# A change to a kernel

A Trainium2 kernel in raw Bass. Each change is traced through the code before it is run; then its result is given, and at the end why.

## The inputs

From the reference program:

~~~python
kernel_name = 'mk_decoder_postln_d2_seqx_r8_6c9b68'
~~~

The reference program's inputs, by name, type and shape:

~~~text
x: float32 [64, 128, 128]
fside_BxSxS_0: float32 [64, 128, 128]
ctx_1024: float32 [64, 120, 128]
L0_attn_wq: float32 [128, 1024]
L0_attn_wk: float32 [128, 1024]
L0_attn_wv: float32 [128, 1024]
L0_attn_wo: float32 [1024, 128]
L0_attn_q_norm_w: float32 [1024]
L0_attn_k_norm_w: float32 [1024]
L0_xattn_Wq: float32 [128, 128]
L0_xattn_bq: float32 [128]
L0_xattn_Wk: float32 [128, 128]
L0_xattn_bk: float32 [128]
L0_xattn_Wv: float32 [128, 128]
L0_xattn_bv: float32 [128]
L0_xattn_Wp: float32 [128, 128]
L0_xattn_bp: float32 [128]
L0_ffn_gate_w: float32 [128, 8]
L0_ffn_ew1: float32 [8, 128, 256]
L0_ffn_ew2: float32 [8, 128, 256]
L0_ffn_ew3: float32 [8, 256, 128]
L0_ffn_sw1: float32 [128, 256]
L0_ffn_sw2: float32 [128, 256]
L0_ffn_sw3: float32 [256, 128]
L1_attn_w_qkv: float32 [128, 384]
L1_attn_w_out: float32 [128, 128]
L1_xattn_Wq: float32 [128, 512]
L1_xattn_Wk: float32 [128, 512]
L1_xattn_Wv: float32 [128, 512]
L1_xattn_Wo: float32 [512, 128]
L1_xattn_bo: float32 [128]
L1_ffn_w_gate: float32 [512, 128]
L1_ffn_w_up: float32 [512, 128]
L1_ffn_w_down: float32 [128, 512]
~~~

## The kernel

This version passes the check below. Parts that the changes do not touch are left out, as marked.

~~~python
from contextlib import ExitStack
import numpy as np
# ... lines 3 to 8 stand in the diff
ACT = mybir.ActivationFunctionType
AX = mybir.AxisListType
P = 128
CTX = 120
WH = 8
NH = 16
HD = P // NH
# ... lines 16 to 18 left out
LN_EPS = 1e-5
RMS_EPS = 1e-6
# ... lines 21 to 26 stand in the diff
        self.slot, self.ring, self.count = r % ring, ring, count
    def __add__(self, k):
# ... lines 29 to 37 left out
    def done(self, per=1, part=None):
        return self.p * (self.ring * per) + (self.slot * per + (per if part is None else part))
    def landed(self):
        return self.p * 16 + 16
def need(eng, sem, value):
    if not isinstance(value, int) or value > 0:
        eng.wait_ge(sem, value)
# ... lines 45 to 54 left out
class Core:
# ... lines 56 to 59 left out
    def sb(self, name, shape, dtype=F32, ctx=None):
        count = int(np.prod(shape[1:]))
        if ctx is None or count >= 64 or dtype == U32:
            return (ctx or self.ctx).enter_context(self.nc.sbuf_tensor(name, shape, dtype))
        part = self.small[:, self.taken:self.taken + count]
        self.taken += count
        return part if len(shape) == 2 else part.rearrange("p (a b) -> p a b", a=shape[1])
    def sem(self, name):
        self.signals.append(self.holder.enter_context(self.nc.semaphore(name)))
        return self.signals[-1]
# ... lines 70 to 72 left out
    def passed(self, last=False):
        self.stale_holder.close()
        self.stale, self.stale_holder, self.signals, self.holder = self.signals, self.holder, [], ExitStack()
        if last:
            with self.nc.Block() as block:
                @block.gpsimd
# ... lines 79 to 85 stand in the diff
    K.W = [K.T[:, 0:512], K.T[:, 512:1024]] + [K.ctx.enter_context(K.nc.psum_tensor(f"psW{i}", [P, 512], F32))[:] for i in (2, 3)]
# ... lines 87 to 105 stand in the diff
    K.xb = K.sb("xb", [P, 2])
    K.rowb = K.sb("rowb", [P, 3, P])
    K.rw = K.sb("rw", [P, 6, P])
    K.gate = K.sb("gate", [P, EXPERTS])
    K.e1 = K.sb("e1", [P, EXPERTS + 1, HID])
    K.e2 = K.sb("e2", [P, EXPERTS + 1, HID])
    K.e3 = K.sb("e3", [P, EXPERTS + 1, 2, P])
    K.tg = K.sb("tg", [P, INNER], BF16)
    K.tu = K.sb("tu", [P, INNER], BF16)
# ... lines 115 to 120 stand in the diff
        wT = K.sb("wT", [P, 3, WH * P], F32, ctx)
        wTs = K.sb("wTs", [P, WH * P], F32, ctx)
        wo = K.sb("wo", [P, WH, P], F32, ctx)
        qkw = K.sb("qkw", [P, 2, WH], F32, ctx)
# ... lines 125 to 131 left out
        with nc.Block() as block:
            @block.sync
            def _(sp):
# ... lines 135 to 142 left out
                sp.dma_start(K.alibi[:], D["c_alibi"]).then_inc(alibi_in, 16)
# ... lines 144 to 149 left out
            def _(pool):
# ... lines 151 to 154 left out
                pool.memset(K.blank[:], 0.0).then_inc(halved, 1)
# ... lines 156 to 186 left out
            def _(act):
                for n, dst in enumerate((K.Gram[:], K.Mself[:, 0:512], K.Mself[:, 512:1024], K.Nself[:, 0:512], K.Nself[:, 512:1024])):
                    act.wait_ge(pe_done, n + 1)
                    act.copy(dst, banks[n][:, 0:dst.shape[1]]).then_inc(taken, 1)
                act.wait_ge(taken, 5)
# ... lines 192 to 201 stand in the diff
        (K.quadmask[:], D["c_quadmask"]),
        (K.gate[:], D["L0_ffn_gate_w"]),
# ... lines 204 to 214 left out
def attend_window(K, D, tag, x_dram, out_dram, nseq):
    nc = K.nc
    ring = 4
    GROUPS, KEYS, PLACE = 4, 48, 64
# ... lines 219 to 226 left out
    K.taken = 0
    with ExitStack() as ctx:
        def sb(name, shape, dtype=F32):
            return K.sb(tag + name, shape, dtype, ctx)
        def sem(name):
            return K.sem(tag + name)
# ... lines 233 to 260 left out
        S_ps, Y_ps, pT_ps, out_ps = sem("S_ps"), sem("Y_ps"), sem("pT_ps"), sem("out_ps")
        xM_sb, Y_sb, exped = sem("xM_sb"), sem("Y_sb"), sem("exped")
        sT_sb, pT_sb, squared, scaled = sem("sT_sb"), sem("pT_sb"), sem("squared"), sem("scaled")
        biased, maxed, inverted, summed = sem("biased"), sem("maxed"), sem("inverted"), sem("summed")
        counted, meaned, normed = sem("counted"), sem("meaned"), sem("normed")
        rooted, eased, lnroot, weighed = sem("rooted"), sem("eased"), sem("lnroot"), sem("weighed")
        cleared, late_in = sem("cleared"), sem("late_in")
# ... lines 268 to 270 left out
        empty = K.slots.rearrange("(i b p) d -> i p b d", b=BLANKS, p=P)
# ... lines 272 to 274 left out
        with nc.Block() as block:
            @block.sync
            def _(sp):
                def step(c):
# ... lines 279 to 288 left out
                    if c.live and c.slot == 0:
                        sp.dma_start(empty[c.p], K.blank[:]).then_inc(K.emptied, 16)
# ... lines 291 to 296 left out
                    if l.live:
                        if not looped(l) and l.n == 0:
                            sp.wait_ge(cleared, CLEARED)
# ... lines 300 to 306 left out
                for dst, src in late[36:]:
                    sp.dma_start(dst, src, allow_slow_non_contiguous=True).then_inc(late_in, 16)
# ... lines 309 to 314 stand in the diff
            def _(pe):
                pe.wait_ge(cleared, CLEARED)
                def step(c):
# ... lines 318 to 334 left out
                    if g.live:
# ... lines 336 to 340 left out
                        pe.matmul(turns[:, 0:2 * P], xT[g.slot][:], K.Gram[:], start=True, stop=True).then_inc(gram_ps, 1)
                    if b.live:
# ... lines 343 to 345 left out
                        for h in range(WH):
                            for i in range(GROUPS):
# ... lines 348 to 351 left out
                                if h == WH - 1:
                                    last.then_inc(S_ps, 1)
# ... lines 354 to 366 left out
                    if t.live:
# ... lines 368 to 370 left out
                        for i in range(GROUPS):
                            for k in range(2):
                                rows = slice(PLACE * k, PLACE * k + KEYS)
# ... lines 374 to 381 left out
            def _(act):
# ... lines 383 to 392 left out
                def exps(e, some):
                    if e.live:
# ... lines 395 to 397 left out
                        for h in some:
                            last = act.activation(head(pr[e.slot], h), head(pr[e.slot], h), ACT.Exp,
                                                  bias=nmax[e.slot % 2][:, h:h + 1], accum_out=tot[e.slot][:, h:h + 1])
# ... lines 401 to 413 left out
            def _(dve):
                for i in range(ring):
                    dve.memset(sT[i][:, 0:BEFORE], 0.0).then_inc(cleared, 1)
                    dve.memset(pr[i][:, 0:WH * PLACE].rearrange("p (h k) -> p h k", k=PLACE)[:, :, KEYS:], 0.0).then_inc(cleared, 1)
                    for at in (0, PLACE):
                        dve.memset(near[i][at:at + BEFORE, 0, :], 0.0).then_inc(cleared, 1)
                def step(c):
# ... lines 421 to 433 left out
                    if n.live:
                        need(dve, lnroot, n.done())
                        need(dve, stored[n.slot], (n - 4).landed())
                        dve.tensor_scalar(xo[n.slot][:], y[n.slot % 2][:], mv[n.slot % 2][:, 0:1], rs[n.slot % 2][:, 0:1],
                                          ALU.subtract, ALU.mult).then_inc(normed, 1)
                    if g.live:
# ... lines 440 to 442 left out
                        for k in range(2):
                            need(dve, squared, g.done(2, 1) if k else (g - 1).done(2))
                            dve.tensor_tensor_reduce(out=junk[:], in0=turns[:, k * P:(k + 1) * P], in1=x[g.slot][:],
                                                     scale=spread[k], scalar=WH * P * spread[k] * RMS_EPS, op0=ALU.mult, op1=ALU.add,
# ... lines 447 to 504 left out
def attend_pairs(K, D, tag, x_dram, out_dram, nseq):
    nc = K.nc
    ring = 4
    J, DH = 4, 64
    gain = DH ** -0.5
    inner = J * P
    wq, wk, wv = (K.wide[:, n, :] for n in range(3))
    wo = K.wideo
    S0, S1 = K.S
    W0, W1, W2, W3 = K.W
    XR, ZR = 5, 9
    K.taken = 0
    with ExitStack() as ctx:
        def sb(name, shape, dtype=F32):
            return K.sb(tag + name, shape, dtype, ctx)
        def sem(name):
            return K.sem(tag + name)
# ... lines 522 to 524 left out
        qT = [sb(f"qT{i}", [P, inner]) for i in range(2)]
        kT = [sb(f"kT{i}", [P, J * CTX]) for i in range(2)]
# ... lines 527 to 559 left out
        in_ps, proj_ps, S_ps, pT_ps, O_ps, V_ps, out_ps = (sem(n) for n in (
            "in_ps", "proj_ps", "S_ps", "pT_ps", "O_ps", "V_ps", "out_ps"))
        xqT_ps, gu_ps, zqT_ps, fout_ps = (sem(n) for n in ("xqT_ps", "gu_ps", "zqT_ps", "fout_ps"))
        in_sb, qk_sb, O_sb, V_sb, xqT_sb, zqT_sb = (sem(n) for n in (
            "in_sb", "qk_sb", "O_sb", "V_sb", "xqT_sb", "zqT_sb"))
        pT_sb = [sem("pT_sb0"), sem("pT_sb1")]
        exped, tanhed, maxed, inverted, weighed = (sem(n) for n in (
# ... lines 567 to 573 left out
        cT = slice(P, P + CTX)
        turned_x = slice(2 * P, 3 * P)
        cols = lambda j: slice(j * P, (j + 1) * P)
        rows = lambda half: slice(DH * half, DH * half + DH)
        def place(j, half):
            return (4 * half + j) * P
        with nc.Block() as block:
# ... lines 581 to 691 left out
            def _(act):
                def exps(b, places):
# ... lines 694 to 699 left out
                    for i in places:
                        last = act.activation(pr[b.slot][:, i * P:i * P + CTX], S0[:, i * P:i * P + CTX], ACT.Exp,
                                              bias=nmax[b.slot % 2][:, i:i + 1], accum_out=tot[b.slot][:, i:i + 1])
# ... lines 703 to 875 left out
def attend_narrow(K, D, tag, x_dram, out_dram, nseq):
    nc = K.nc
    units, G, J = 2, 4, 4
    part_rows = K.results[0:3 * nseq * P, :].rearrange("(i p a) d -> i p a d", p=P, a=3)
    ring, uring, ucount = 4, 4 * units, nseq * units
    behind = 2
    K.taken = 0
# ... lines 883 to 888 left out
    with ExitStack() as ctx:
        def sb(name, shape, dtype=F32):
            return K.sb(tag + name, shape, dtype, ctx)
        def sem(name):
            return K.sem(tag + name)
        x = [sb(f"x{i}", [P, P]) for i in range(ring)]
        parts = [sb(f"parts{i}", [P, 3, P]) for i in range(ring)]
# ... lines 896 to 905 left out
        Qm = [sb(f"Qm{i}", [P, J * P]) for i in range(2)]
# ... lines 907 to 928 left out
        shared_ps, proj_ps, S_ps, pT_ps, O_ps, inv_ps = (sem(n) for n in (
# ... lines 930 to 932 left out
        exped, halves, spun_sb, maxed, inverted, spread = (sem(n) for n in (
            "exped", "halves", "spun_sb", "maxed", "inverted", "spread"))
        summed, counted, meaned, normed = (sem(n) for n in ("summed", "counted", "meaned", "normed"))
        cleared, masked, eased, lnroot = sem("cleared"), sem("masked"), sem("eased"), sem("lnroot")
        W = K.W
        span = (-4 * units, 2 * ring * units, (nseq - 3) // ring * ring * units, (nseq + behind + 2) * units)
        wq, wk, wv, wout = (K.rw[:, n, :] for n in (0, 1, 2, 5))
        rows = lambda g: slice(32 * g, 32 * g + 32)
        with nc.Block() as block:
# ... lines 942 to 1032 left out
            def _(act):
                def step(u):
# ... lines 1035 to 1040 left out
                    for n, (g, m) in enumerate(heads((u.slot - 1) % units)):
# ... lines 1042 to 1045 left out
                        if e.live:
                            cols = slice(n * P, (n + 1) * P)
                            at = G * m + g
                            last = act.activation(pr[e.slot % 4][:, cols], K.S[e.slot % 2][:, cols], ACT.Exp,
                                                  bias=nmax[e.slot % 4][:, n:n + 1], accum_out=tot[k.slot][:, at:at + 1])
# ... lines 1051 to 1054 left out
            def _(dve):
                for i in range(ring):
                    dve.memset(Vx[i][:], 0.0).then_inc(cleared, 1)
                dve.wait_ge(cleared, ring)
                def step(u):
# ... lines 1060 to 1113 left out
                    if u.live:
# ... lines 1115 to 1117 left out
                        dve.tensor_reduce(nmax[u.slot % 4][:], src, AX.X, ALU.max, negate=True).then_inc(maxed, 1)
# ... lines 1119 to 1122 left out
            def _(pool):
                K.clear(pool)
                def step(u):
                    j, i = u.slot % units, item(u)
                    b, q, l, k, o = i + 1, i + 3, i + 4, i + (-1), i + (-behind)
                    if j == 0:
                        if b.live:
# ... lines 1130 to 1135 left out
                            pool.tensor_tensor(Qm[s][:].rearrange("p (j q) -> p j q", j=J),
                                               qk[b.slot][:, 0:P].rearrange("p (j q) -> p j q", j=1).to_broadcast([P, J, P]),
                                               K.quadmask[:].rearrange("p (j q) -> p j q", q=1).to_broadcast([P, J, P]),
                                               ALU.mult).then_inc(masked, 1)
# ... lines 1140 to 1171 left out
                    if q.live:
                        pool.tensor_scalar(x[q.slot][:], whole[s][:], pmv[s][:, 0:1], prs[s][:, 0:1],
                                           ALU.subtract, ALU.mult).then_inc(pnormed, 1)
                    if o.live:
                        pool.tensor_scalar(xo[o.slot][:], y[z][:], mv[z][:, 0:1], rs[z][:, 0:1],
                                           ALU.subtract, ALU.mult).then_inc(normed, 1)
# ... lines 1178 to 1183 left out
def attend_keys_major(K, D, tag, x_dram, routed, nseq):
    nc = K.nc
    ring = 4
# ... lines 1187 to 1193 stand in the diff
    before = (6, 7, 5, 0, 1, 2, 3, 4)
    W0, W1 = K.W[2], K.W[3]
    K.taken = 0
    with ExitStack() as ctx:
        def sb(name, shape, dtype=F32):
            return K.sb(tag + name, shape, dtype, ctx)
        def sem(name):
            return K.sem(tag + name)
# ... lines 1202 to 1210 stand in the diff
        rest = [sb(f"rest{i}", [P, 2, G * J]) for i in range(2)]
        diag = [sb(f"diag{i}", [P, J * (P + 1)], BF16) for i in range(2)]
        NB = [sb(f"NB{i}", [P, J * P], BF16) for i in range(2)]
        onesb = sb("onesb", [P, P], BF16)
        gbq = sb("gbq", [P, 1])
# ... lines 1216 to 1225 left out
        rs = [sb(f"rs{i}", [P, 1]) for i in range(2)]
        xo = [sb(f"xo{i}", [P, P]) for i in range(ring)]
# ... lines 1228 to 1233 stand in the diff
        stored = [sem(f"stored{i}") for i in range(ring)]
        in_ps, proj_ps, S_ps, nb_ps, T_ps, ctx_ps, O_ps, Ot_ps, oT_ps, y_ps = (sem(n) for n in (
# ... lines 1236 to 1250 stand in the diff
        def put(dst, src, eng, bias):
            s = src.rearrange("p (g j d) -> p g j d", g=G, j=J)
            first, second = three(dst)[:, :, :, 0:HD], dst[:, :, 96:96 + HD]
            if bias is None:
# ... lines 1255 to 1262 left out
            return t, k, k // 2, mine, tuple(g ^ 2 for g in mine), 2 * (r // 2)
        with nc.Block() as block:
# ... lines 1265 to 1276 stand in the diff
                    z = c - 6
                    if z.live:
                        need(sp, turned_sb, z.done())
                        sp.dma_start(routed.xT[:, bass.ds(z.n, 1), :].rearrange("p a d -> p (a d)"),
                                     xoT[z.slot][:]).then_inc(xT_out[z.slot], 16)
                    if o.live:
# ... lines 1283 to 1292 stand in the diff
                    sp.wait_ge(xT_out[i], 16 * len(range(i, nseq, ring)))
            @block.tensor
            def _(pe):
                pe.wait_ge(cleared, ring)
                pe.wait_ge(ready, 2)
                def scores(c, r):
# ... lines 1299 to 1331 stand in the diff
                    need(pe, exped, t.done(2 * R, 4 * ck + 4))
                    if ck == 0:
                        need(pe, v_sb, t.done())
                        need(pe, put_ctx, t.done())
                        need(pe, scaled, (t - 1).done(2))
                    size = sizes[ck]
                    for j in range(J):
                        for g in range(G):
                            cols = slice(0, P) if j < 3 else slice(P, 2 * P)
                            last = pe.matmul(W1[rows(g), cols], Vx[t.slot][0:size, ck, g, 32 * j:32 * j + 32],
                                             PT[2 * ck + g // 2][0:size, 512 * (g % 2) + P * j:512 * (g % 2) + P * j + P],
                                             start=(ck == 0 and j == 0), stop=(ck == 1 and j == J - 1))
# ... lines 1344 to 1355 stand in the diff
                    if m.live:
                        need(pe, split, m.done(5))
# ... lines 1358 to 1364 left out
                    if a.live:
                        need(pe, x_in[a.slot], a.p * 32 + 32)
                        pe.transpose(W0[:, 0:P], x[a.slot][:], K.ident[:]).then_inc(in_ps, 1)
# ... lines 1368 to 1377 left out
                    if n.live:
                        need(pe, scaled, n.done(2))
                        pe.transpose(W0[:, 384:512], O[n.slot % 2][:], K.ident[:]).then_inc(oT_ps, 1)
# ... lines 1381 to 1383 left out
                    if o.live:
                        need(pe, O_sb, o.done())
                        pe.transpose(W1[:, 2 * P:3 * P], OT[o.slot % 2][:, 0:P], K.ident[:])
# ... lines 1387 to 1401 stand in the diff
            @block.scalar
            def _(act):
                act.wait_ge(ready, 2)
                def exps(c, r):
                    t, k, ck, _, _, _ = round_of(c, r)
                    if t.live:
                        need(act, O_ps if ck == 1 else ctx_ps, (t - 1).done(G))
                        for n in range(2):
                            need(act, T_ps, t.done(2 * R, 2 * k + 1 + n))
# ... lines 1411 to 1425 stand in the diff
                        need(act, in_ps, a.done())
                        if n.live:
# ... lines 1428 to 1430 left out
                        act.copy(xf[a.slot][:, 0:P], W0[:, 0:P]).then_inc(in_sb, 1)
# ... lines 1432 to 1439 left out
            def _(dve):
                for i in range(ring):
                    dve.memset(Vx[i][:], 0.0).then_inc(cleared, 1)
                dve.wait_ge(cleared, ring)
                for i in range(ring):
                    for ck in range(2):
                        dve.memset(three(Vx[i][:, ck])[:, :, :, HD:HD + 1], 1.0).then_inc(cleared, 1)
                        dve.memset(Vx[i][:, ck, :, 96 + HD:97 + HD], 1.0).then_inc(cleared, 1)
                dve.wait_ge(cleared, ring * 5)
                def maxima(c, r):
                    _, _, _, _, sg, j0 = round_of(c, r)
                    if c.live:
                        need(dve, split, (c - 2).done(5))
                        for n in range(2):
                            need(dve, S_ps, c.done(2 * R, 2 * r + n + 1))
                            src = S[turn[2 * r + n]].rearrange("p (j k) -> p j k", j=2)[:, :, 0:CTX + P]
# ... lines 1456 to 1462 stand in the diff
                        first = W1[:, 2 * P:3 * P].rearrange("p (g r) -> p g r", g=G)[:, :, 0:27].rearrange(
                            "p g (j a) -> p g j a", a=9)
                        second = W1[:, 3 * P:4 * P].rearrange("p (g r) -> p g r", g=G)
                        r = rec[n.slot % 2][:].rearrange("p (g j) -> p g j", g=G)
                        d = O[n.slot % 2][:].rearrange("p (g j d) -> p g j d", g=G, j=J)
                        dve.reciprocal(r[:, :, 0:3], first[:, :, :, HD]).then_inc(inverted, 1)
                        dve.reciprocal(r[:, :, 3], second[:, :, HD]).then_inc(inverted, 1)
                    if n.live:
                        need(dve, inverted, n.done(2))
                        dve.tensor_tensor(d[:, :, 0:3, :], first[:, :, :, 0:HD],
                                          r[:, :, 0:3].rearrange("p g (j a) -> p g j a", a=1).to_broadcast([P, G, 3, HD]),
                                          ALU.mult).then_inc(scaled, 1)
# ... lines 1475 to 1482 stand in the diff
                        need(dve, y_ps, w.done())
# ... lines 1484 to 1489 stand in the diff
                        dve.bn_stats(stats[w.slot % 2][:], y[w.slot % 2][:]).then_inc(counted, 1)
                    if w.live:
                        need(dve, counted, w.done())
                    if m.live:
                        need(dve, nb_ps, m.done())
                        dve.tensor_copy(NB[m.slot % 2][:], W0[:]).then_inc(nb_sb, 1)
# ... lines 1496 to 1506 left out
                    if z.live:
                        need(dve, xT_out[z.slot], (z - 4).landed())
                        dve.tensor_copy(xoT[z.slot][:], W0[:, P:2 * P]).then_inc(turned_sb, 1)
                    if w.live:
                        dve.bn_aggr(mv[w.slot % 2][:], stats[w.slot % 2][:]).then_inc(meaned, 1)
                    if n.live:
# ... lines 1513 to 1516 left out
                        dve.tensor_copy(oT[n.slot % 2][:], W0[:, 384:512]).then_inc(oT_sb, 1)
                    maxima(c, 2)
                    if w.live:
# ... lines 1520 to 1522 left out
                        dve.tensor_scalar(xo[w.slot][:], y[w.slot % 2][:], mv[w.slot % 2][:, 0:1], rs[w.slot % 2][:, 0:1],
                                          ALU.subtract, ALU.mult).then_inc(normed, 1)
# ... lines 1525 to 1527 left out
            def _(pool):
                K.clear(pool)
                pool.memset(onesb[:], 1.0).then_inc(ready, 1)
# ... lines 1531 to 1533 left out
                pool.tensor_scalar(gbq[:], K.xb[:, 0:1], gain, 1.0, ALU.mult, ALU.mult).then_inc(ready, 1)
# ... lines 1535 to 1541 stand in the diff
                        need(pool, nb_ps, (m - 2).done())
                        top = nmax[s][:].rearrange("p (g j) -> p j g", g=G)
                        none = zeros[:].rearrange("p (j g) -> p j g", g=G)
                        r1, r2 = (rest[s][:, i, :].rearrange("p (j g) -> p j g", g=G) for i in range(2))
                        part = [diag[s][:].rearrange("p (j a) -> p j a", j=J)[:, :, 4 * i:4 * i + 97:32] for i in range(3)]
                        pool.tensor_tensor(part[0], top, none, ALU.add).then_inc(split, 1)
                        need(pool, split, m.done(5, 1))
                        pool.tensor_tensor(r1, top, part[0], ALU.subtract).then_inc(split, 1)
                        need(pool, split, m.done(5, 2))
                        pool.tensor_tensor(part[1], r1, none, ALU.add).then_inc(split, 1)
                        need(pool, split, m.done(5, 3))
                        pool.tensor_tensor(r2, r1, part[1], ALU.subtract).then_inc(split, 1)
# ... lines 1554 to 1566 stand in the diff
                        need(pool, normed, (w - 2).done())
                        pool.tensor_tensor(ve[w.slot % 2][:], mv[w.slot % 2][:, 1:2], K.eps[:], ALU.add).then_inc(eased, 1)
# ... lines 1569 to 1581 left out
def experts_sparse(K, D, tag, routed, nseq):
    nc = K.nc
    T = 2 * P
# ... lines 1585 to 1587 left out
    ring = 4
# ... lines 1589 to 1593 left out
    K.taken = 0
    with ExitStack() as ctx:
        def sb(name, shape, dtype=F32):
            return K.sb(tag + name, shape, dtype, ctx)
        def sem(name):
            return K.sem(tag + name)
# ... lines 1600 to 1628 left out
        xb = [sb(f"xb{i}", [P, ROW]) for i in range(deep)]
# ... lines 1630 to 1650 left out
        W = K.W
        G, R = W[0], W[1]
# ... lines 1653 to 1659 left out
        with nc.Block() as block:
            @block.sync
            def _(sp):
# ... lines 1663 to 1671 left out
                def step(b):
                    need(sp, kept[b.slot], (b - deep).landed())
                    sp.dma_start(xb[b.slot][:], slot_blocks[b.n]).then_inc(xb_in[b.slot], 16)
# ... lines 1675 to 1767 left out
            def _(act):
# ... lines 1769 to 1775 left out
                def step(b):
# ... lines 1777 to 1785 left out
                    if t.live:
                        need(act, bout_ps, t.done())
                        need(act, kept[(t - ring).slot], (t - ring).landed())
                        act.activation(ob[t.slot % ring][:], W[2 + t.slot % 2][:, 0:P], ACT.Identity,
                                       scale=xb[t.slot][:, P + 1:P + 2]).then_inc(ob_sb, 1)
# ... lines 1791 to 1796 left out
            def _(dve):
# ... lines 1798 to 1872 left out
                dve.tensor_copy(x[:, :, P:P + 1].bitcast(U32), token[:].rearrange("p (s a) -> p s a", a=1)).then_inc(placed, 1)
                dve.tensor_copy(x[:, :, P + 1:P + 2], p1[:]).then_inc(placed, 1)
                for h in range(2):
                    dve.tensor_tensor(past[:, h], ends[0:1, h * EXPERTS:(h + 1) * EXPERTS, :].rearrange(
                        "p e a -> p a e").to_broadcast([1, few, EXPERTS]), count[0:1, 0:few].rearrange(
                        "p (b a) -> p b a", a=1).to_broadcast([1, few, EXPERTS]), ALU.is_le).then_inc(gating, 1)
# ... lines 1879 to 1901 left out
                def step(b):
                    if b.live:
# ... lines 1904 to 1910 left out
                        dve.tensor_tensor(bgu[b.slot % 2][:].rearrange("p b t -> p (b t)"), bgh[:],
                                          K.S[b.slot % 2][:, 512:512 + T], ALU.mult).then_inc(bgated, 1)
# ... lines 1913 to 1934 left out
                for t in range(3):
                    dve.tensor_scalar(ternq[t], ternq[t], ROUND, 1.0, ALU.subtract, ALU.min).then_inc(ternary, 1)
# ... lines 1937 to 1940 left out
            def _(pool):
                K.clear(pool)
                pool.wait_ge(placed, 4)
                pool.wait_ge(K.emptied, 16 * (nblocks // BLANKS))
# ... lines 1945 to 1964 left out
def constants(nseq):
# ... lines 1966 to 1970 left out
    alibi = np.where((key > q) | (key < q - 16) | (key < 0), f(-1e9), slopes[:, None, None] * (key - q).astype(f)).astype(f)
# ... lines 1972 to 1974 left out
    gain = f(HD ** -0.5)
    return {
# ... lines 1977 to 1988 left out
        "c_quadmask": (np.arange(P)[:, None] % 32 // HD == np.arange(4)[None, :]).astype(f),
        "c_rope": np.ascontiguousarray(np.concatenate([spin[0] * gain, spin[0], spin[1] * gain, spin[1]], 1)),
# ... lines 1991 to 1997 stand in the diff
           for name in ("wq", "wk", "wv")},
        "t_gate": lay(a["L1_ffn_w_gate"].T), "t_up": lay(a["L1_ffn_w_up"].T),
        "t_down": lay(a["L1_ffn_w_down"].reshape(P, 4, P).transpose(2, 1, 0).reshape(P, INNER)),
    }
# ... lines 2002 to 2013 stand in the diff
            experts_sparse(K, D, "experts_", R, nseq)
# ... lines 2015 to 2023 left out
    D = {name: nc.dram_tensor(f"in_{name}", a.shape, mybir.dt.from_np(a.dtype), kind="ExternalInput").ap()
         for name, a in arrays.items()}
# ... lines 2026 to 2030 left out
~~~

## The check

Each version is built for the chip and then run in the instruction-level simulator with its race detector on. The run must end, and the outputs must be finite and agree with the reference within bounds. A version can fail by a data race, a semaphore race, a deadlock, NaN or inf, wrong values, a read of memory that it has not written, or a refusal by the build. The simulator fills memory that was never written with NaN and refuses most reads of bytes that still belong to an earlier tile. The race detector takes semaphore waits and drains, with what follows from them, as order. Queue order serves between TensorE's matmuls and transposes, except in the row-tile case below; on another engine it does not order a compute instruction's write after an earlier compute instruction's read, whatever the distance. It also counts as data races, when nothing orders them, two engines on one PSUM bank and 32-partition quadrant, reads included; two matmuls from different row tiles of one tiling mode into one bank and quadrant; and two Pool instructions in which different Q7 cores both read or both write the same 16 partitions, the cores being counted from each operand's start partition. A wait on an engine's compute instruction covers its earlier compute instructions. Most reads of SBUF or PSUM bytes last written under another tensor's name are refused, padding included.

## Change 1, to the kernel above

~~~diff
--- before.py
+++ after.py
@@ -3,6 +3,7 @@
 import concourse.bass as bass
 from concourse import mybir
 F32 = mybir.dt.float32
+F32R = mybir.dt.float32r
 BF16 = mybir.dt.bfloat16
 U32 = mybir.dt.uint32
 ALU = mybir.AluOpType
@@ -21,6 +22,7 @@
 ROUND = 1.5 * 2.0 ** 23
 ROW = P + 2
 BLANKS = 8
+UPPER = 0xFFFFF000
 class At:
     def __init__(self, p, r, ring, count):
         self.p = p + r // ring if r // ring else p
@@ -79,7 +81,7 @@
                 def _(pool):
                     self.clear(pool)
             self.stale_holder.close()
-def allocate(K):
+def allocate(K, early):
     K.SS = K.ctx.enter_context(K.nc.psum_tensor("psS", [P, 2048], F32))
     K.S = [K.SS[:, 0:1024], K.SS[:, 1024:2048]]
     K.T = K.ctx.enter_context(K.nc.psum_tensor("psT", [P, 1024], F32))
@@ -87,19 +89,14 @@
     K.pr = [K.sb(f"pr{i}", [P, 1024]) for i in range(4)]
     K.ident = K.sb("ident", [P, P])
     K.identb = K.sb("identb", [P, P], BF16)
-    K.alibi = K.sb("alibi", [P, WH * 48])
     K.causal = K.sb("causal", [P, 4 * P], BF16)
     K.quadmask = K.sb("quadmask", [P, 4])
     K.rope = K.sb("rope", [P, 4 * P])
     K.unround = K.sb("unround", [P, 1])
     K.emptied = K.ctx.enter_context(K.nc.semaphore("emptied"))
     K.zeros = K.sb("zeros", [P, 2, P])
-    K.blank = K.sb("blank", [P, BLANKS, ROW])
     K.half = K.sb("half", [P, 2])
     K.eps = K.sb("eps", [P, 1])
-    K.Mself = K.sb("Mself", [P, WH * P])
-    K.Nself = K.sb("Nself", [P, WH * P])
-    K.Gram = K.sb("Gram", [P, 2 * P])
     K.wide = K.sb("wide", [P, 3, 4 * P])
     K.wideo = K.sb("wideo", [P, 4, P])
     K.xw = K.sb("xw", [P, 4, P])
@@ -115,6 +112,11 @@
     K.td = K.sb("td", [P, 4, P], BF16)
     K.tmean = K.sb("tmean", [P, 3])
     K.tstep = K.sb("tstep", [P, 3])
+    K.alibi = K.sb("alibi", [P, WH * 48], F32, early)
+    K.Mself = K.sb("Mself", [P, WH * P], F32, early)
+    K.Nself = K.sb("Nself", [P, WH * P], F32, early)
+    K.Gram = K.sb("Gram", [P, 2 * P], F32, early)
+    K.blank = K.sb("blank", [P, BLANKS, ROW], F32, early)
 def set_up(K, D):
     nc = K.nc
     with ExitStack() as ctx:
@@ -192,10 +194,10 @@
         K.passed()
 def late_loads(K, D):
     return [
-        (K.xw[:, 0, :], D["L0_xattn_Wq"]), (K.xw[:, 1, :], D["L0_xattn_Wk"]),
+        (K.xw[:, 0, :], D["t_xq"]), (K.xw[:, 1, :], D["t_xk"]),
         (K.xw[:, 2, :], D["L0_xattn_Wv"]), (K.xw[:, 3, :], D["L0_xattn_Wp"]),
-        (K.xb[:, 0:1], D["L0_xattn_bq"].rearrange("(d a) -> d a", a=1)),
-        (K.xb[:, 1:2], D["L0_xattn_bk"].rearrange("(d a) -> d a", a=1)),
+        (K.xb[:, 0:1], D["t_bq"].rearrange("(d a) -> d a", a=1)),
+        (K.xb[:, 1:2], D["t_bk"].rearrange("(d a) -> d a", a=1)),
         (K.rowb[:, 0, :], D["L0_xattn_bv"].rearrange("(a d) -> a d", a=1).to_broadcast([P, P])),
         (K.rowb[:, 1, :], D["L0_xattn_bp"].rearrange("(a d) -> a d", a=1).to_broadcast([P, P])),
         (K.rowb[:, 2, :], D["L1_xattn_bo"].rearrange("(a d) -> a d", a=1).to_broadcast([P, P])),
@@ -309,6 +311,7 @@
                 for i in range(nseq // ring, empty.shape[0]):
                     sp.dma_start(empty[i], K.blank[:]).then_inc(K.emptied, 16)
                 sp.wait_ge(late_in, 16 * len(late))
+                sp.wait_ge(K.emptied, 16 * empty.shape[0])
                 for i in range(ring):
                     sp.wait_ge(stored[i], 16 * len(range(i, nseq, ring)))
             @block.tensor
@@ -1187,7 +1190,10 @@
     G, J, R = 4, 4, 4
     gain = HD ** -0.5
     sizes = (CTX, P)
-    places = (slice(0, CTX), slice(CTX, CTX + P))
+    WIDE = 2 * P + CTX
+    queries, keys = slice(0, P), slice(P, WIDE)
+    places = (slice(2 * P, WIDE), slice(P, 2 * P))
+    LOADS = 6 * 16
     S = [K.SS[:, 512 * i:512 * i + 512] for i in range(3)]
     T = [K.T[:, 0:512], K.T[:, 512:1024], K.SS[:, 1536:2048]]
     turn = (0, 1, 2, 0, 1, 2, 0, 1)
@@ -1202,9 +1208,10 @@
         x = [sb(f"x{i}", [P, P]) for i in range(ring)]
         cx = [sb(f"cx{i}", [P, P]) for i in range(ring)]
         res = [sb(f"res{i}", [P, P]) for i in range(ring)]
-        xf = [sb(f"xf{i}", [P, 2 * P + CTX + P]) for i in range(ring)]
-        qT = [sb(f"qT{i}", [P, P]) for i in range(2)]
-        Qm = [sb(f"Qm{i}", [P, J * P]) for i in range(ring)]
+        xf = [sb(f"xf{i}", [P, 2 * P]) for i in range(ring)]
+        low = [sb(f"low{i}", [P, WIDE]) for i in range(2)]
+        high = [sb(f"high{i}", [P, WIDE]) for i in range(2)]
+        pack = [sb(f"pack{i}", [P, J, WIDE]) for i in range(ring)]
         Vx = [sb(f"Vx{i}", [P, 2, G, P]) for i in range(ring)]
         PT = K.pr
         nmax = [sb(f"nmax{i}", [P, G * J]) for i in range(2)]
@@ -1228,6 +1235,10 @@
         xoT = [sb(f"xoT{i}", [P, P]) for i in range(ring)]
         x_in = [sem(f"x_in{i}") for i in range(ring)]
         f_in = [sem(f"f_in{i}") for i in range(ring)]
+        c_in = [sem(f"c_in{i}") for i in range(ring)]
+        parts_out = [sem(f"parts_out{i}") for i in range(ring)]
+        pack_in = [sem(f"pack_in{i}") for i in range(ring)]
+        top_sb, low_sb, v_ps = sem("top_sb"), sem("low_sb"), sem("v_ps")
         xT_out = [sem(f"xT_out{i}") for i in range(ring)]
         turned_ps, turned_sb = sem("turned_ps"), sem("turned_sb")
         res_in = [sem(f"res_in{i}") for i in range(ring)]
@@ -1236,15 +1247,13 @@
             "in_ps", "proj_ps", "S_ps", "nb_ps", "T_ps", "ctx_ps", "O_ps", "Ot_ps", "oT_ps", "y_ps"))
         in_sb, qk_sb, v_sb, nb_sb, exped, O_sb, oT_sb = (sem(n) for n in (
             "in_sb", "qk_sb", "v_sb", "nb_sb", "exped", "O_sb", "oT_sb"))
-        cleared, ready, masked, put_ctx, split, maxed = (sem(n) for n in (
-            "cleared", "ready", "masked", "put_ctx", "split", "maxed"))
+        cleared, ready, put_ctx, split, maxed = (sem(n) for n in (
+            "cleared", "ready", "put_ctx", "split", "maxed"))
         inverted, scaled = sem("inverted"), sem("scaled")
         joined, summed, counted, meaned, eased, lnroot, normed = (sem(n) for n in (
             "joined", "summed", "counted", "meaned", "eased", "lnroot", "normed"))
         span = (-4, 8, (nseq - 4) // ring * ring, nseq + 7)
         wq, wk, wv, wout = (K.xw[:, n, :] for n in range(4))
-        cT, kT = slice(2 * P, 2 * P + CTX), slice(2 * P + CTX, 2 * P + CTX + P)
-        every = slice(2 * P, 2 * P + CTX + P)
         rows = lambda g: slice(32 * g, 32 * g + 32)
         def three(v):
             return v[:, :, 0:3 * 41].rearrange("p g (j a) -> p g j a", a=41)
@@ -1265,12 +1274,28 @@
             @block.sync
             def _(sp):
                 def step(c):
-                    a, l, s, o = c + 4, c + 3, c, c - 5
+                    a, l, s, o, e, h = c + 4, c + 3, c, c - 5, c + 1, c + 2
+                    if e.live:
+                        need(sp, parts_out[e.slot], e.p * 32 + 32)
+                        need(sp, T_ps, (e - 4).done(2 * R))
+                        for n in range(4):
+                            to = pack[e.slot][n::4, :, :]
+                            of = K.parts[e.slot].rearrange("(j s) h n -> s j h n", j=J)
+                            if n // 2 == n % 2:
+                                sp.dma_start(to, of[:, :, n // 2, :]).then_inc(pack_in[e.slot], 16)
+                            else:
+                                sp.dma_start(to[:, :, queries], of[:, :, n // 2, queries]).then_inc(pack_in[e.slot], 16)
+                                sp.dma_start(to[:, :, keys], of[:, :, n % 2, keys]).then_inc(pack_in[e.slot], 16)
                     if a.live:
                         need(sp, in_sb, (a - 4).done())
                         need(sp, put_ctx, (a - 4).done())
                         sp.dma_start(x[a.slot][:], x_dram[a.n]).then_inc(x_in[a.slot], 16)
                         sp.dma_start(cx[a.slot][0:CTX, :], D["ctx_1024"][a.n]).then_inc(x_in[a.slot], 16)
+                        need(sp, v_ps, (a - 4).done())
+                        sp.dma_start(xf[a.slot][:, P:2 * P], D["t_fside"][a.n]).then_inc(f_in[a.slot], 16)
+                    if l.live:
+                        need(sp, parts_out[(l - 2).slot], (l - 2).p * 32 + 32)
+                        sp.dma_start(low[l.slot % 2][:, 2 * P:], D["t_ctxq"][l.n]).then_inc(c_in[l.slot], 16)
                     if s.live:
                         need(sp, joined, (s - 4).done())
                         sp.dma_start(res[s.slot][:], x_dram[s.n]).then_inc(res_in[s.slot], 16)
@@ -1283,10 +1308,11 @@
                         need(sp, normed, o.done())
                         sp.dma_start(routed.x[:, bass.ds(o.n, 1), 0:P].rearrange("p a d -> p (a d)"),
                                      xo[o.slot][:]).then_inc(stored[o.slot], 16)
-                    if l.live:
-                        need(sp, T_ps, (l - 4).done(2 * R, 4))
-                        sp.dma_start(xf[l.slot][:, P:2 * P], D["t_fside"][l.n]).then_inc(f_in[l.slot], 16)
-                        sp.dma_start(xf[l.slot][:, cT], D["t_ctx"][l.n]).then_inc(f_in[l.slot], 16)
+                    if h.live:
+                        need(sp, pack_in[h.slot], (h - 4).p * LOADS + LOADS)
+                        need(sp, low_sb, h.done())
+                        sp.dma_start(K.parts[h.slot][:, 0, :], high[h.slot % 2][:]).then_inc(parts_out[h.slot], 16)
+                        sp.dma_start(K.parts[h.slot][:, 1, :], low[h.slot % 2][:]).then_inc(parts_out[h.slot], 16)
                 pipeline(sp, step, ring, nseq, *span)
                 for i in range(ring):
                     sp.wait_ge(stored[i], 16 * len(range(i, nseq, ring)))
@@ -1299,33 +1325,43 @@
                     t, k, ck, tg, sg, j0 = round_of(c, r)
                     size = sizes[ck]
                     if c.live and r == 0:
-                        need(pe, masked, c.done())
-                        need(pe, qk_sb, c.done(2))
+                        need(pe, pack_in[c.slot], c.p * LOADS + LOADS)
+                    def down(n, j):
+                        if t.live:
+                            g, to = tg[n], T[turn[2 * r + n]]
+                            pe.matmul(to[0:size, P * j:P * j + P], pack[t.slot][rows(g), j, places[ck]].bitcast(F32R),
+                                      pack[t.slot][rows(g), j, queries].bitcast(F32R), start=(j == 0), stop=False)
+                    def across(n, j):
+                        if c.live:
+                            g, to = sg[n], S[turn[2 * r + n]]
+                            last = pe.matmul(to[:, 256 * j:256 * j + CTX + P], pack[c.slot][rows(g), j0 + j, queries].bitcast(F32R),
+                                             pack[c.slot][rows(g), j0 + j, keys].bitcast(F32R), start=True, stop=True)
+                            if j == 1:
+                                last.then_inc(S_ps, 1)
                     for n in range(2):
                         h = 2 * r + n
-                        g, to = tg[n], T[turn[h]]
                         if t.live:
                             h0 = before[h]
                             of, k0, _, _, _, _ = round_of(c if h0 < h else c - 1, h0 // 2)
                             need(pe, exped, of.done(2 * R, 2 * k0 + h0 % 2 + 1))
-                            pe.matmul(to[0:size, :], xf[t.slot][rows(g), every][:, places[ck]], Qm[t.slot][rows(g), :],
-                                      start=True, stop=False)
-                        g, to = sg[n], S[turn[h]]
+                        down(n, 0)
                         if c.live:
                             need(pe, maxed, (c if before[h] < h else c - 1).done(2 * R, before[h] + 1))
-                            pe.matmul(to[:, 0:CTX + P], Qm[c.slot][rows(g), P * j0:P * j0 + P],
-                                      xf[c.slot][rows(g), every], start=True, stop=True)
+                        across(n, 0)
+                    down(0, 1)
+                    down(1, 1)
+                    across(0, 1)
+                    down(0, 2)
+                    down(1, 2)
+                    across(1, 1)
+                    down(0, 3)
+                    down(1, 3)
                     for n in range(2):
-                        h = 2 * r + n
-                        g, to = tg[n], T[turn[h]]
                         if t.live:
                             need(pe, nb_sb, t.done())
+                            g, to = tg[n], T[turn[2 * r + n]]
                             pe.matmul(to[0:size, :], onesb[rows(g), 0:size], NB[t.slot % 2][rows(g), :],
                                       start=False, stop=True).then_inc(T_ps, 1)
-                        g, to = sg[n], S[turn[h]]
-                        if c.live:
-                            pe.matmul(to[:, 256:256 + CTX + P], Qm[c.slot][rows(g), P * j0 + P:P * j0 + 2 * P],
-                                      xf[c.slot][rows(g), every], start=True, stop=True).then_inc(S_ps, 1)
                 def weigh(t, ck):
                     if not t.live:
                         return
@@ -1344,12 +1380,13 @@
                             if j == J - 1:
                                 last.then_inc(O_ps if ck == 1 else ctx_ps, 1)
                 def step(c):
-                    a, b, m, n, o, w = c + 2, c + 1, c - 1, c - 3, c - 2, c - 4
+                    a, h, b, m, n, o, w = c + 3, c + 2, c + 1, c - 1, c - 3, c - 2, c - 4
                     z, v = c - 5, c - 6
                     scores(c, 0)
                     weigh(c - 2, 0)
+                    if h.live:
+                        need(pe, qk_sb, h.done(2))
                     if b.live:
-                        need(pe, qk_sb, b.done(2))
                         need(pe, v_sb, b.done())
                     if w.live:
                         need(pe, summed, w.done())
@@ -1387,15 +1424,16 @@
                         pe.transpose(W1[:, 3 * P:4 * P], OT[o.slot % 2][:, P:2 * P], K.ident[:]).then_inc(Ot_ps, 1)
                     if a.live:
                         need(pe, in_sb, a.done())
-                        need(pe, f_in[a.slot], a.p * 32 + 32)
+                        need(pe, f_in[a.slot], a.landed())
                     if n.live:
                         need(pe, oT_sb, n.done())
                     if z.live:
                         need(pe, turned_sb, z.done())
                     if a.live:
                         pe.matmul(W0[:, 0:P], wq, xf[a.slot][:, 0:P], start=True, stop=True)
-                        pe.matmul(W0[:, P:2 * P], wk, xf[a.slot][:, P:2 * P], start=True, stop=True)
-                        pe.matmul(W0[:, 2 * P:3 * P], xf[a.slot][:, P:2 * P], wv, start=True, stop=True).then_inc(proj_ps, 1)
+                        pe.matmul(W0[:, P:2 * P], wk, xf[a.slot][:, P:2 * P], start=True, stop=True).then_inc(proj_ps, 1)
+                    if h.live:
+                        pe.matmul(W0[:, 2 * P:3 * P], xf[h.slot][:, P:2 * P], wv, start=True, stop=True).then_inc(v_ps, 1)
                     if n.live:
                         pe.matmul(W0[:, 384:512], oT[n.slot % 2][:], wout, start=True, stop=True).then_inc(y_ps, 1)
                 pipeline(pe, step, ring, nseq, *span)
@@ -1411,15 +1449,15 @@
                             act.activation(PT[k][0:sizes[ck], 512 * n:512 * n + 512], T[turn[2 * r + n]][0:sizes[ck], :],
                                            ACT.Exp).then_inc(exped, 1)
                 def step(c):
-                    b, a, m, o, n, w = c + 1, c + 2, c - 1, c - 2, c - 3, c - 4
-                    if b.live:
-                        need(act, proj_ps, b.done())
+                    h, b, a, m, o, n, w = c + 2, c + 1, c + 3, c - 1, c - 2, c - 3, c - 4
+                    if h.live:
+                        need(act, proj_ps, h.done())
+                        need(act, v_ps, b.done())
                         if w.live:
                             need(act, y_ps, w.done())
-                        need(act, masked, (b - 2).done())
-                        act.activation(qT[b.slot % 2][:], W0[:, 0:P], ACT.Identity, bias=gbq[:], scale=gain).then_inc(qk_sb, 1)
-                        need(act, O_ps, (b - 4).done(G))
-                        act.activation(xf[b.slot][:, kT], W0[:, P:2 * P], ACT.Identity, bias=K.xb[:, 1:2]).then_inc(qk_sb, 1)
+                        need(act, parts_out[c.slot], c.p * 32 + 32)
+                        act.activation(low[h.slot % 2][:, 0:P], W0[:, 0:P], ACT.Identity, bias=gbq[:], scale=gain).then_inc(qk_sb, 1)
+                        act.activation(low[h.slot % 2][:, P:2 * P], W0[:, P:2 * P], ACT.Identity, bias=K.xb[:, 1:2]).then_inc(qk_sb, 1)
                     exps(c, 0)
                     exps(c, 1)
                     if a.live:
@@ -1456,7 +1494,7 @@
                             dve.tensor_reduce(nmax[c.slot % 2][:, J * sg[n] + j0:J * sg[n] + j0 + 2], src, AX.X, ALU.max,
                                               negate=True).then_inc(maxed, 1)
                 def step(c):
-                    n, b, w, a, m = c - 3, c + 1, c - 4, c + 2, c - 1
+                    n, h, b, w, a, m = c - 3, c + 2, c + 1, c - 4, c + 3, c - 1
                     if n.live:
                         need(dve, Ot_ps, n.done())
                         need(dve, oT_ps, (n - 2).done())
@@ -1475,8 +1513,11 @@
                         dve.tensor_tensor(d[:, :, 3, :], second[:, :, 0:HD],
                                           r[:, :, 3:4].to_broadcast([P, G, HD]), ALU.mult).then_inc(scaled, 1)
                     if b.live:
-                        need(dve, proj_ps, b.done())
-                        need(dve, qk_sb, b.done(2))
+                        need(dve, v_ps, b.done())
+                        if h.live:
+                            need(dve, qk_sb, h.done(2))
+                        elif w.live:
+                            need(dve, y_ps, w.done())
                         need(dve, O_ps, (b - 4).done(G))
                         put(Vx[b.slot][:, 1], W0[:, 2 * P:3 * P], dve, K.rowb[:, 0, :]).then_inc(v_sb, 1)
                     if w.live:
@@ -1484,6 +1525,12 @@
                         need(dve, joined, w.done())
                         need(dve, normed, (w - 2).done())
                         dve.tensor_tensor(y[w.slot % 2][:], W0[:, 384:512], yb[w.slot % 2][:], ALU.add).then_inc(summed, 1)
+                    if h.live:
+                        need(dve, qk_sb, h.done(2))
+                        need(dve, c_in[h.slot], h.landed())
+                        need(dve, parts_out[c.slot], c.p * 32 + 32)
+                        dve.tensor_scalar(high[h.slot % 2][:].bitcast(U32), low[h.slot % 2][:].bitcast(U32), UPPER, None,
+                                          ALU.bitwise_and).then_inc(top_sb, 1)
                     maxima(c, 0)
                     if w.live:
                         need(dve, summed, w.done())
@@ -1535,7 +1582,7 @@
                 pool.wait_ge(ready, 2)
                 pool.wait_ge(cleared, ring * 5)
                 def step(c):
-                    m, b, v, w = c - 1, c + 1, c - 3, c - 4
+                    h, m, b, v, w = c + 2, c - 1, c + 1, c - 3, c - 4
                     if m.live:
                         s = m.slot % 2
                         need(pool, maxed, m.done(2 * R))
@@ -1554,13 +1601,13 @@
                         need(pool, split, m.done(5, 4))
                         pool.tensor_tensor(part[2], r2, none, ALU.add).then_inc(split, 1)
                     if b.live:
-                        need(pool, qk_sb, b.done(2, 1))
                         need(pool, O_ps, (b - 4).done(G))
                         need(pool, x_in[b.slot], b.p * 32 + 32)
-                        pool.tensor_tensor(Qm[b.slot][:].rearrange("p (j q) -> p j q", j=J),
-                                           qT[b.slot % 2][:].rearrange("p (j q) -> p j q", j=1).to_broadcast([P, J, P]),
-                                           K.quadmask[:].rearrange("p (j q) -> p j q", q=1).to_broadcast([P, J, P]),
-                                           ALU.mult).then_inc(masked, 1)
+                    if h.live:
+                        need(pool, top_sb, h.done())
+                        pool.tensor_tensor(low[h.slot % 2][:], low[h.slot % 2][:], high[h.slot % 2][:],
+                                           ALU.subtract).then_inc(low_sb, 1)
+                    if b.live:
                         put(Vx[b.slot][0:CTX, 0], cx[b.slot][0:CTX, :], pool, None).then_inc(put_ctx, 1)
                     if w.live:
                         need(pool, meaned, w.done())
@@ -1991,7 +2038,12 @@
     }
 def turned(a):
     lay = np.ascontiguousarray
+    def by_place(v):
+        return lay(v.reshape(*v.shape[:-1], 4, 4, HD).swapaxes(-3, -2).reshape(v.shape))
     return {
+        "t_xq": by_place(a["L0_xattn_Wq"]), "t_xk": by_place(a["L0_xattn_Wk"]),
+        "t_bq": by_place(a["L0_xattn_bq"]), "t_bk": by_place(a["L0_xattn_bk"]),
+        "t_ctxq": lay(by_place(a["ctx_1024"]).transpose(0, 2, 1)),
         **{f"t_{name}": lay(a[key].transpose(0, 2, 1)) for name, key in (
             ("x", "x"), ("fside", "fside_BxSxS_0"), ("ctx", "ctx_1024"))},
         **{f"t_{name}": lay(a[f"L0_attn_{name}"].reshape(P, WH, P).transpose(2, 1, 0).reshape(P, WH * P))
@@ -2002,12 +2054,15 @@
 def build(nc, D, out, nseq):
     with ExitStack() as ctx:
         K = Core(nc, ctx)
-        allocate(K)
+        early = ExitStack()
+        allocate(K, early)
         K.slots = nc.dram_tensor("slots", [(2 * nseq + 16) * P, ROW], F32, kind="Internal").ap()
+        K.parts = nc.dram_tensor("parts", [4, P, 2, 2 * P + CTX], F32, kind="Internal").ap()
         K.results = nc.dram_tensor("results", [(3 * nseq + BLANKS) * P, P], F32, kind="Internal").ap()
         set_up(K, D)
         mid = [nc.dram_tensor(f"between{i}", [nseq, P, P], F32, kind="Internal").ap() for i in range(4)]
         attend_window(K, D, "self0_", D["x"], mid[0], nseq)
+        early.close()
         with ExitStack() as held:
             R = Routed(K, nseq, held)
             attend_keys_major(K, D, "cross0_", mid[0], R, nseq)
~~~

### Trace

1. The hunks in order.
 - New names `F32R` and `UPPER = 0xFFFFF000`.
 - `allocate(K, early)`: `alibi`, `Mself`, `Nself`, `Gram`, `blank` move to an early stack.
 - `late_loads`: the q/k weights and biases come from `t_xq`, `t_xk`, `t_bq`, `t_bk`.
 - `attend_window`: SP now waits on `K.emptied`.
 - `attend_keys_major` constants: `WIDE = 376`, `queries`, `keys`, `places`, `LOADS = 96`.
 - Buffers: `xf` shrinks; `low`, `high`, `pack` arrive; `qT`, `Qm` go.
 - Semaphores: `c_in`, `parts_out`, `pack_in`, `top_sb`, `low_sb`, `v_ps` arrive; `masked` goes.
 - SP: loads, a DRAM bounce through `K.parts`, and the read back into `pack`.
 - PE: per-j float32r score matmuls; projections one step earlier; the V product split off.
 - ACT, DVE, Pool: q/k into `low`, mask into `high`, residue back into `low`.
 - `turned` permutes; `build` makes `parts` and closes `early`.

2. Early stack. Can a DMA still read `blank` after `early.close()`? `empty.shape[0]` is (2n+16)/8 = n/4+2. One `empty[c.p]` DMA per four items gives n/4, and the tail `range(nseq // ring, empty.shape[0])` gives 2. `sp.wait_ge(K.emptied, 16 * empty.shape[0])` thus waits for exactly all of them. `Gram` and `alibi` are shown only in set-up and the window stage. `early` is filled last and closed before `held`, so it comes off the end.

3. Space. Freed per partition: 1536+4096+4096+1024+4160 = 14912 B. Added: `low` and `high` 6016, `pack` 24064, less `xf` 3968, `qT` 1024, `Qm` 8192: net 16896. The cross stage grows by 1984 B. The total cannot be formed from the printed lines.

4. Layout. `by_place` takes feature g·32+j·8+d to row j·32+g·8+d. `"(j s) h n -> s j h n"` gives s = 8g+d, and `pack[n::4]` puts it on partition 32g+4d+n, inside `rows(g)`. For n=0 both sides are high; n=1 has query high, key low; n=2 has query low, key high; n=3 both low. The sum is (qh+ql)(kh+kl). DMAs: one each for n=0,3 and two each for n=1,2, six in all, matching 96. Columns 0:128 and 128:376 cover every byte of `pack`, and the four n cover every partition.

5. Keys order. Keys are now fside (128) then context (120); `places` gives chunk 0 = 256:376 (120) and chunk 1 = 128:256 (128), matching `sizes`. The maximum does not depend on order. Weights, biases and ctx are permuted alike; V stays unpermuted.

6. Values. Masking 12 low bits leaves 12 significant bits; the residue is exact and short. The mask runs on uint32 views, where the Trainium skill says AND is exact on the 32-bit lane with a raw immediate.

7. Score matmuls. Do `down` j=1..3 with `start=False` add to stale data? j=0 starts; the Trainium skill says that clears the whole 2 KiB bank over the written quadrants. Output rows 0:120 or 0:128 touch all four quadrants, so j=1..3 overwrite disjoint columns and the ones×`NB` product then adds. In each bank one g is used between reuses, so one row tile. n=0 and n=1 use different banks. Reuse is preceded by the `exped` and `maxed` waits, still placed before the first write of each n. `S_ps` still rises n=0 then n=1.

8. Low/high/parts ring, first trips. SP step -4 loads x0 and fside 0; step -3 loads ctxq into `low[0]`. PE and ACT at -3 do item 0's transpose, copy and projection. At -2 ACT writes `low[0]` 0:256, DVE waits `qk_sb` 2 and `c_in` 16 and writes `high`, Pool subtracts after `top_sb`, SP stores after `low_sb`. At -1 SP waits `parts_out` 32 and fills `pack[0]`; PE uses it at step 0. No wait in this chain looks forward.

9. Reuse, middle trip c. ACT writes `low[(c+2)%2]` after `parts_out` of c, whose two stores followed `low_sb`; DVE's `high` has the same wait. The ctxq DMA for c+3 waits `parts_out` of c+1, the same parity. The store to `parts[h.slot]` waits `pack_in` of h-4. `pack` of c+1 waits all eight `T_ps` of c-3, behind which lie its `across` reads. `xf` 128:256 waits `v_ps` of a-4, the last reader.

10. Bank W0, shared by PE, ACT and DVE. Step c-1 ends with `proj_ps` for c+2, `v_ps` for c+1, `y_ps` for c-4. ACT waits all three, DVE waits `qk_sb` 2 of c+2, then reads V and y. PE's next W0 writes wait `qk_sb`, `v_sb`, `summed`.

11. Last trips of W0. At c=n-3 `a` is dead but `h` lives: the V product follows waits on `oT_sb` and `turned_sb`. At c=n-2 `h` is dead and b lives: DVE takes the `elif`, `y_ps` of w, issued after that V product. At c=n-1 DVE's y read waits `y_ps`. Is any pair uncovered? None appears in the printed lines; the middle W0 waits are left out.

12. Semaphores. A later `pack_in` round needs `T_ps` of the earlier item, so PE has passed its wait. A later `parts_out` round needs the `low_sb` chain, which follows ACT's and DVE's waits. `c_in` and `f_in` are single DMAs with `landed()`.

13. Deadlock in steady state. SP step c ends on `low_sb` of c+2, needing DVE's early part of step c, hence PE step c-1, hence `pack` c-1, loaded at SP step c-2. The `T_ps` wait at SP step c looks at c-3. The cycle does not close.

14. Legality. float32r views are new: FP32 PSUM output, 32-row operands, 128 and 248 moving columns. The Trainium skill does not say whether operands landed by a plain fp32 DMA may be viewed so; this is the residual builder risk.

15. Weighing. No printed line fails. The riskiest new access is DVE's V read of W0 beside ACT's earlier q/k read, closed by `need(dve, qk_sb, h.done(2))` and its `elif`. Space and float32r acceptance remain the open risks. The forecast is a pass.

Verdict before the run: it passes the check (chance of passing: 74 in 100).

### Result

The version passed the check.

## Why change 1 passed

A near version failed with a data race:

~~~text
RaceCondition: Single-core race (core 0)
WRITE(cross0_pack0) without proper synchronization with prior op READ(cross0_pack0) which is PE instruction #4110, but this WRITE is only synchronized with PE instructions through #4075. The current op is SDMA packets on HWDGE queue of SP (qSPDynamicHW) engines 0,1,2,3,4,5,6,7,8,9,10,11,12,13,14,15 (#642 on engine 0).
Prior Instruction I-5349 :  PE Matmult wait:S[cross0_exped]>=2 out=[dt.float32@psS_set+1536:[[2048, 128], [1, 128]]] in=[dt.float32r@cross0_pack0_set+96256:[[1504, 32], [1, 128]], dt.float32r@cross0_pack0_set+96384:[[1504, 32], [1, 128]]] start_tensor_calc=True stop_tensor_calc=False tile_size=(32, 128) tile_position=(64, 0) 
[cut]
~~~

From that version to this one:

~~~diff
--- before.py
+++ after.py
@@ -1278,5 +1278,5 @@
                     if e.live:
                         need(sp, parts_out[e.slot], e.p * 32 + 32)
-                        need(sp, T_ps, (e - 4).done(2 * R, 4))
+                        need(sp, T_ps, (e - 4).done(2 * R))
                         for n in range(4):
                             to = pack[e.slot][n::4, :, :]
@@ -1601,4 +1601,7 @@
                         need(pool, split, m.done(5, 4))
                         pool.tensor_tensor(part[2], r2, none, ALU.add).then_inc(split, 1)
+                    if b.live:
+                        need(pool, O_ps, (b - 4).done(G))
+                        need(pool, x_in[b.slot], b.p * 32 + 32)
                     if h.live:
                         need(pool, top_sb, h.done())
@@ -1606,6 +1609,4 @@
                                            ALU.subtract).then_inc(low_sb, 1)
                     if b.live:
-                        need(pool, O_ps, (b - 4).done(G))
-                        need(pool, x_in[b.slot], b.p * 32 + 32)
                         put(Vx[b.slot][0:CTX, 0], cx[b.slot][0:CTX, :], pool, None).then_inc(put_ctx, 1)
                     if w.live:
~~~

The place easiest to break is the refill of `pack`. SP at step c loads item c+1 into the slot item c-3 used, and `need(sp, T_ps, (e - 4).done(2 * R))` holds it for all eight `T_ps` increments of that item. Each increment sits on the closing ones×`NB` matmul, behind the `down` reads.

The near version waited for `done(2 * R, 4)`. With `k // 2` as the chunk, four increments cover chunk 0 only. The message names the pair: an SDMA write of `cross0_pack0` on SP's queue, ordered through PE #4075, against the read by #4110. That read's operands start at 96256 = 64·1504, `queries` at partition 64, and at 96384, 128 further: `places[1]`, chunk 1, with start set, hence `down` with j=0. The full count covers it.

The moved Pool waits do not supply this order along the printed `low_sb` and `parts_out` chain. The store of item c+1 follows Pool's step c-1, whose `O_ps` wait is for item c-4, one item short of c-3.

The deciding rule, from the check's text and the message, is that a DMA write must be ordered, by waits or drains and what follows from them, after every earlier read of the same bytes by an engine's compute instruction. Neither version was run on a chip.

The trace in hindsight. The forecast was right, and step 9 decided it: "waits all eight `T_ps` of c-3". The near run confirms that the count of eight matters. Step 15 gave the W0 read as the riskiest access, while the run that failed broke on `pack`, which step 9 had closed. Recounted: 14912 B freed, 16896 B added, 1984 B net; six DMAs make 96. The pass settles, for the build and simulator, the space doubt of step 3 and the float32r doubt of step 14. Steps 3 and 11 rested partly on left-out lines. Step 13 did not follow Pool's `O_ps` wait ahead of the subtract; it is for item c-3 at step c.

To carry over. When a buffer is refilled by DMA from a ring and its readers run in several rounds, check that the refill's wait counts the last round that reads any refilled byte, here all eight `T_ps` increments and not the first four.
